# A change to a kernel

A Trainium2 kernel in raw Bass. Each change is traced through the code before it is run; then its result is given, and at the end why.

## The inputs

From the reference program:

~~~python
kernel_name = 'mk_vit_tower_d2_tok_img768_r4_ec25e6'
~~~

The reference program's inputs, by name, type and shape:

~~~text
x: float32 [16, 3, 96, 96]
L0_tok_ln1_g: float32 [768]
L0_tok_ln1_b: float32 [768]
L0_tok_W: float32 [768, 192]
L0_tok_b: float32 [192]
L0_tok_ln2_g: float32 [192]
L0_tok_ln2_b: float32 [192]
L0_tok_cls_token: float32 [192]
L0_tok_pos_embed: float32 [1, 37, 192]
L0_attn_log_slope: float32 [12]
L0_attn_Wq: float32 [192, 192]
L0_attn_Wk: float32 [192, 192]
L0_attn_Wv: float32 [192, 192]
L0_attn_Wo: float32 [192, 192]
L0_attn_Wg1: float32 [192, 16]
L0_attn_Wg2: float32 [16, 192]
L0_attn_ln_w: float32 [192]
L0_attn_ln_b: float32 [192]
L0_ffn_norm1_w: float32 [192]
L0_ffn_w_qkv: float32 [192, 1152]
L0_ffn_w_out: float32 [768, 192]
L0_ffn_norm2_w: float32 [192]
L0_ffn_w_router: float32 [192, 16]
L0_ffn_w_gate_up: float32 [16, 192, 768]
L0_ffn_w_down: float32 [16, 384, 192]
L1_attn_w_qkv: float32 [576, 192]
L1_attn_g_qkv: float32 [192]
L1_attn_w_proj: float32 [192, 192]
L1_attn_g_proj: float32 [192]
L1_ffn_gate_weight: float32 [8, 192]
L1_ffn_gate_bias: float32 [8]
L1_ffn_w1: float32 [8, 128, 192]
L1_ffn_w2: float32 [8, 192, 128]
L1_ffn_w3: float32 [8, 128, 192]
L1_ffn_sw1: float32 [128, 192]
L1_ffn_sw2: float32 [192, 128]
L1_ffn_sw3: float32 [128, 192]
~~~

## The kernel

This version passes the check below. Parts that the changes do not touch are left out, as marked.

~~~python
from contextlib import ExitStack
import numpy as np
import concourse.bass as bass
from concourse import mybir
ALU = mybir.AluOpType
ACT = mybir.ActivationFunctionType
AX = mybir.AxisListType
F32 = mybir.dt.float32
BF16 = mybir.dt.bfloat16
U32 = mybir.dt.uint32
IMAGES = 16
PATCHES = 36
SEQ = PATCHES + 1
PER_TILE = 3
ROWS = PER_TILE * SEQ
TILES = -(-IMAGES // PER_TILE)
GROUP = 3
GROUPS = TILES // GROUP
COLS = GROUP * ROWS
TOKENS = IMAGES * SEQ
PITCH = 112
PADDED = TILES * PITCH
E = 192
KH = E // 2
KT = E - 128
WIDE = 128 + 2 * KT
PD = 768
PCH = PD // 128
HEADS = 12
# ... lines 30 to 34 left out
EXPERTS1, FF1 = 8, 128
MASKED = -1e30
TERN_K, TERN_V, TERN_OUT, TERN_ALL = 256, 512, 512 + E, 512 + 2 * E
# ... lines 38 to 41 left out
BLOCKS = (ASSIGNED + EXPERTS0 * (BLOCK - 1)) // BLOCK
OVERFLOW = BLOCKS - EXPERTS0
MORE = -(-TOKENS // BLOCK) - 1
SLOTS = BLOCKS * BLOCK
STAGES = {"first": range(EXPERTS0 + 3), "late": range(EXPERTS0 + 3, BLOCKS)}
# ... lines 47 to 51 left out
CONST_AT = {}
# ... lines 53 to 57 left out
LN_PATCH, LN_EMBED, LN_H0, LN_DECAY, LN_H1, RMS_GQA, RMS_MOE, LN_H2, RMS_TERN, RMS_PROJ, LN_H3 = range(11)
# ... lines 59 to 76 left out
def vit_tower(nc, consts, patches, patch_cols, w_patch, ln1_gb, rows_e, pos_rows, cls_rows, slopes, wqk1, wv1, wo1, wg1, wg2,
              norm_wide, wqk2, wv2, wout2, wrouter0, w_gate_up, w_down, w_tern, g_tern, w_gate1, gate_bias,
              w13, w2, out):
    with ExitStack() as ctx:
        S = Semaphores(nc, ctx)
        def sb(name, shape, dt=F32):
            return ctx.enter_context(nc.sbuf_tensor(name, shape, dt))
        c_sb = sb("consts_sb", [128, CONST_WIDTH])
        xs_dram = nc.dram_tensor("xs_dram", (PADDED, WIDE), F32, kind="Internal").ap()
        ys_dram = nc.dram_tensor("ys_dram", (2 * PADDED + SLOTS, E), F32, kind="Internal").ap()
# ... lines 87 to 106 left out
        wr1_sb = sb("wr1_sb", [128, 2, EXPERTS1])
# ... lines 108 to 110 left out
        def const(name, rows=128):
            at, width = CONST_AT[name]
# ... lines 113 to 118 left out
        half_neg = sb("half_neg", [ROWS, TILES])
# ... lines 120 to 133 left out
        patch_all = part(area_a, 0, PITCH, "t n", t=TILES, n=PD)
        patch_x = patch_all[0:ROWS]
        w13_all = part(area_a, 0, 128, "e n", e=EXPERTS1 + 1, n=3 * FF1)
        w13_wide, w13_tall = w13_all[:, :, 0:2 * FF1], w13_all[:, :, 2 * FF1:]
        patch_t = part(area_b, 0, 128, "g c n", g=GROUPS, c=PCH, n=COLS)
        w2_sb = part(area_b, 0, FF1, "e n", e=EXPERTS1 + 1, n=E)
        stats = sb("stats", [ROWS, TILES, 2, 6])
# ... lines 141 to 149 left out
        x_t = sb("x_t", [128, 2, TILES * ROWS])
# ... lines 151 to 156 left out
        PB = 3
# ... lines 158 to 161 left out
        pos_all, cls_all = (area_e[0:PITCH, (PCH + n) * E:(PCH + n + 1) * E] for n in range(2))
# ... lines 163 to 175 left out
        q2_mixed = part(area_e, PB * HEADS * ROWS, 128, "x i h s", x=2, i=TILES * PER_TILE, h=3, s=SEQ)
# ... lines 177 to 183 left out
        rsum = sb("rsum", [ROWS, TILES, HEADS])
        o2_t = part(area_b, 0, 128, "c n", c=PCH, n=TILES * ROWS)
# ... lines 186 to 191 stand in the diff
        slot_id, slot_tmp, slot_blank, source_u, dest_u = (
            part(area_d, TILES * BLOCK + 4 * TILES * BLOCKS + n * BLOCKS, 128, "n", n=BLOCKS) for n in range(5))
# ... lines 194 to 207 left out
        rt = [sb(f"rt{n}", [ROWS, TILES, EXPERTS0]) for n in range(6)]
        rden = sb("rden", [ROWS, TILES, 2])
        XB, YB = 8, 3
# ... lines 211 to 214 left out
        yb = part(area_c, XB * WIDE + 512 + 4 * FF0, 128, "s n", s=YB, n=E)
        yg_all = part(area_c, 8 * TILES * ROWS - 2 * TILES * E, PITCH, "k t n", k=2, t=TILES, n=E)
        yg = yg_all[0:ROWS]
        xr_all = part(area_d, 2 * TILES * E, PITCH, "t n", t=TILES, n=WIDE)
# ... lines 219 to 234 left out
        dq_wide = [part(area, at, 128, "i h s", i=GROUP * PER_TILE, h=3, s=SEQ)
                   for area, at in ((area_b, (EXPERTS1 + 1) * E + 2 * COLS), (area_e, 6500))]
# ... lines 237 to 242 left out
        o3_c = part(area_b, (EXPERTS1 + 1) * E, 128, "s n", s=2, n=COLS)
        o3 = o_rows
        comb1 = rt[5][:, :, 0:EXPERTS1]
        psum = [ctx.enter_context(nc.psum_tensor(f"slot{n}", [128, 2, 512], F32)) for n in range(RING)]
        def by_tile(slot, width=E, rows=ROWS):
            return slot[:].rearrange("p b (s x) -> p (b s) x", s=2)[0:rows, 0:GROUP, 0:width]
        def tile_cols(t):
            return slice(t * ROWS, (t + 1) * ROWS)
        def group_tiles(g):
            return range(g * GROUP, (g + 1) * GROUP)
        def gt(g):
            return slice(g * GROUP, (g + 1) * GROUP)
        def gcols(g, n=COLS):
            return slice(g * COLS, g * COLS + n)
        def on_tiles(ap, n=GROUP):
            return ap.unsqueeze(1).to_broadcast([ap.shape[0], n, ap.shape[1]])
        def along(ap, n):
            return ap.unsqueeze(2).to_broadcast([ap.shape[0], ap.shape[1], n])
        slot_of = {}
        ring = {"uses": 0, "freed": [[] for _ in range(RING)]}
        def take(pe, key, *freed_by):
            n = ring["uses"] % RING
            for s, value in ring["freed"][n]:
                pe.wait_ge(S[s], value)
            ring["freed"][n] = list(freed_by)
            ring["uses"] += 1
            slot_of[key] = psum[n]
            return psum[n]
# ... lines 271 to 278 left out
        WHOLE = [min(GROUP, TOKENS // ROWS - g * GROUP) for g in range(GROUPS)]
        WHOLE_ROWS = TOKENS // ROWS * ROWS
        def whole_tiles(g):
            at = g * COLS
            return out[at:at + WHOLE[g] * ROWS, :].rearrange("(t p) n -> p t n", p=ROWS)
# ... lines 284 to 289 stand in the diff
            mm, tr = nc.tensor.matmul, nc.tensor.transpose
            def busy(bank, products):
                for _ in range(products):
                    mm(bank, ident_bf[:], on_tiles(ident_bf[:], 4), start=True, stop=True)
            def rows_to_columns(src, g, key, ready, *freed_by):
                slot = take(pe, key, *freed_by)
                for c, rows in enumerate((128, KT)):
                    for i, t in enumerate(group_tiles(g)):
# ... lines 298 to 300 left out
            def half(n):
                return slice(KT * n, KT * n + KT)
            def project_rows(lhs, w, g, key, ready, *freed_by):
                slot = take(pe, key, *freed_by)
                for i, t in enumerate(group_tiles(g)):
                    for c in range(2):
                        last = mm(by_tile(slot, w.shape[2])[:, i, :], lhs[:, c, tile_cols(t)], w[:, c, :],
                                  start=(c == 0), stop=(c == 1))
                last.then_inc(S[ready], 1)
            def project_split(lhs, w, g, key, ready, *freed_by):
                slot = take(pe, key, *freed_by)
                tiles = by_tile(slot, w.shape[2])
                for i, t in enumerate(group_tiles(g)):
                    mm(tiles[:, i, :], lhs[:, 0, tile_cols(t)], w[:, 0, :], start=(i % 2 == 0), stop=False,
                       skip_group_check=True)
                for i, side in ((0, half(0)), (2, half(1)), (1, half(0))):
                    last = mm(tiles[:, i, :], lhs[side, 1, tile_cols(g * GROUP + i)], w[side, 1, :], start=False, stop=True,
                              skip_group_check=True)
                last.then_inc(S[ready], 1)
            pe.wait_ge(S["ln1_loaded"], 16)
            pe.wait_ge(S["w_patch_loaded"], 16)
            slot = take(pe, "embed_rows", ("bias_rows_ready", 1))
            for c in range(PCH):
                mm(slot[0:ROWS, 0, 0:E], ln1_sb[:, 1, c:c + 1].to_broadcast([128, ROWS]), wp_sb[:, c, :],
# ... lines 325 to 327 left out
            for c in range(PCH):
                last = mm(slot[0:ROWS, 1, 0:E], ones[:, 0:ROWS], wg_patch[:, c, :], start=(c == 0), stop=(c == PCH - 1))
            last.then_inc(S["w_sums_done"], 1)
            for g in range(GROUPS):
                pe.wait_ge(S[f"patch_cols{g}"], 16)
                slot = take(pe, ("embed", g), ("embed_biased", g + 1))
                for i in range(GROUP):
                    for c in range(PCH):
                        last = mm(by_tile(slot)[:, i, :], patch_t[:, g, c, i * ROWS:(i + 1) * ROWS], wg_patch[:, c, :],
# ... lines 337 to 341 left out
            for g in range(GROUPS):
                pe.wait_ge(S["x_normed"], g + 1)
# ... lines 344 to 376 left out
            def decay_values(t):
                slot = take(pe, ("decay_out", t), ("o1_gated", t + 1))
                pe.wait_ge(S["energy_decayed"], 2 * t + 2)
                for m in range(3):
                    for j in range(4):
                        at = t * E + (4 * m + j) * HD1
# ... lines 383 to 395 left out
            for t in range(TILES):
                pe.wait_ge(S["qk1_silu"], 3 * (t // GROUP) + 3)
# ... lines 398 to 424 left out
            for g in range(GROUPS):
                pe.wait_ge(S["x_normed"], 2 + g + 1)
# ... lines 427 to 437 left out
            def masked_scores2(t):
                slot = take(pe, ("score2", t), ("below_max2", t + 1))
                images = images_of(t)
                for b in range(2):
# ... lines 442 to 445 left out
                    mm(masked, ident_bf[0:ROWS, 0:ROWS], on_tiles(causal_bf[:], 2 * images), start=True, stop=False,
                       skip_group_check=True)
# ... lines 448 to 467 left out
            def attend2(t):
# ... lines 469 to 473 left out
                for i in range(images_of(t)):
                    v = v2_image(t * PER_TILE + i)
                    at = slice(i * SEQ, (i + 1) * SEQ)
# ... lines 477 to 489 left out
            pe.wait_ge(S["o2_t_blank"], 2)
            for t in range(TILES):
                pe.wait_ge(S["qk2_rotated"], 4 * (t // GROUP) + 4)
                masked_scores2(t)
                if t >= 3:
                    pe.wait_ge(S["v2_copied"], (t - 3) // GROUP + 1)
# ... lines 496 to 509 left out
            for g in range(GROUPS):
                pe.wait_ge(S["x_normed"], 4 + g + 1)
# ... lines 512 to 569 left out
            mm(slot[:, 0, 0:2], ones[0:KH, :], tern_abs[:], start=True, stop=True).then_inc(S["tern_sum_done"], 1)
            def run_blocks(when):
# ... lines 572 to 578 left out
                def block_up(n):
# ... lines 580 to 582 left out
                    for m in range(FF0 // 128):
                        for side in range(2):
                            at = side * FF0 + m * 128
                            mm(slot[:, side, m * BLOCK:(m + 1) * BLOCK], up_wide[n % HELD][:, at:at + 128],
                               xb_t[:, n % 2, 0, :], start=(m == 0), stop=False, skip_group_check=True)
                    for m in range(FF0 // 128):
                        for side in range(2):
                            half = slice(KT * side, KT * side + KT)
# ... lines 591 to 614 left out
            late = late_needed(pe)
# ... lines 616 to 627 left out
            def project_ints(g):
# ... lines 629 to 638 left out
                for x in range(2):
                    slot = take(pe, ("qk3", g, x), ("qk3_scaled", 2 * g + x + 1))
                    for b in range(2):
                        for c in range(2):
                            at = b * TERN_K + x * 128
# ... lines 644 to 656 left out
            def attend3(t):
# ... lines 658 to 660 left out
                for i in range(images_of(t)):
                    for m in range(3):
                        for j in range(4):
                            head = 4 * m + j
                            triple, q_at = head // 3, head % 3 * SEQ
                            at = (t * PER_TILE + i) * V3 + head * (HD1 + 1)
                            last = mm(slot[32 * j:32 * j + 32, 0, m * ROWS + i * SEQ:m * ROWS + (i + 1) * SEQ],
                                      v3_flat[0:rows, at:at + 32],
# ... lines 669 to 671 left out
            def turn_back3(t):
                rows = images_of(t) * SEQ
                pe.wait_ge(S["o3_columns"], t + 1)
                slot = take(pe, ("o3_rows", t), ("o3_scaled", t + 1))
# ... lines 676 to 679 left out
            for t in range(TILES):
                if t == 1:
                    project_ints(1)
                pe.wait_ge(S["qk3_scaled"], 2 * (t // GROUP) + 2)
# ... lines 684 to 686 left out
                if t >= 2:
                    pe.wait_ge(S["v3_edges"], 2)
                    pe.wait_ge(S["v3_scaled"], (t - 2) // GROUP + 1)
# ... lines 690 to 707 left out
            order = [EXPERTS1] + list(range(EXPERTS1))
            shared = []
            for g in range(GROUPS):
                pe.wait_ge(S["x_normed"], 6 + g + 1)
                rows_to_columns(xn, g, ("x4_t", g), "x_turned", ("x_t_ready", 8 + 2 * g + 2))
                if not shared:
                    shared = take_up(0)
                pe.wait_ge(S["x_t_ready"], 8 + 2 * g + 1)
# ... lines 716 to 723 stand in the diff
                feed_down(n - 1, w2_sb[:, order[n - 1]].unsqueeze(1), 1, n)
        @block.sync
        def _(sp):
            def load(dst, src, sem):
                sp.dma_start(dst, src).then_inc(S[sem], 16)
            first = CONST_AT["is_patch"][0] + 1
            load(wp_sb[:], w_patch.rearrange("(c p) e -> p c e", p=128), "w_patch_loaded")
            load(ln1_sb[:], ln1_gb, "ln1_loaded")
            load(patch_t[:, 0], patch_cols[0], "patch_cols0")
            for t in group_tiles(0):
                load(patch_all[:, t, :], patches[t], "patch_loaded0")
            load(re_all[:], rows_e, "rows_loaded")
            load(patch_t[:, 1], patch_cols[1], "patch_cols1")
            load(c_sb[:, 0:first], consts[:, 0:first], "ident_loaded")
            load(pos_all, pos_rows, "pos_loaded")
            load(cls_all, cls_rows, "pos_loaded")
            for t in group_tiles(1):
                load(patch_all[:, t, :], patches[t], "patch_loaded1")
            load(c_sb[:, first:], consts[:, first:], "consts_loaded")
            load(slope_all[:], slopes, "slopes_loaded")
            load(wqk1_all[:], wqk1, "w_attn1_loaded")
            load(wv1_sb[:], wv1, "w_attn1_loaded")
            load(wo1_sb[:], wo1, "w_attn1_loaded")
            load(wg1_sb[:], wg1, "w_attn1_loaded")
            load(wg2_sb[:], wg2, "w_attn1_loaded")
            load(nwide_sb[:], norm_wide, "norm_cols_loaded")
            load(wqk2_all[:], wqk2, "w_attn2_loaded")
            load(wv2_sb[:], wv2, "w_attn2_loaded")
            load(wout2_sb[:], wout2.rearrange("(c p) n -> p c n", p=128), "w_attn2_loaded")
            load(wr0_sb[:], wrouter0, "w_attn2_loaded")
            load(wt_sb[:], w_tern.rearrange("(c p) n -> p c n", p=KH), "w_tern_loaded")
            load(gt_all[:], g_tern, "g_tern_loaded")
            load(wr1_sb[:], w_gate1, "w_ff1_loaded")
            load(gb_all[:], gate_bias, "w_ff1_loaded")
            tail = (TILES - 1) * PITCH + TOKENS - (TILES - 1) * ROWS
            for k in range(2):
                rows = ys_dram[k * PADDED + tail:(k + 1) * PADDED, :]
                load(rows, patches[TILES - 1, PITCH - rows.shape[0]:, 0:E], "ys_blanked")
                edges = ys_dram[k * PADDED:k * PADDED + tail // PITCH * PITCH, :].rearrange("(t p) n -> t p n", p=PITCH)
                load(edges[:, ROWS, :], patches[0:TILES - 1, ROWS, 0:E], "ys_blanked")
            def expert_of(b):
                return b if b < EXPERTS0 else overflow_expert[b - EXPERTS0]
            def load_up(n):
                if n >= HELD:
                    sp.wait_ge(S["block_up"], 2 * (n - HELD + 1))
                load(held[n % HELD][:, 0:UP_WIDTH], w_gate_up[expert_of(n)], f"block_up_loaded{n % HELD}")
            def load_down(n):
                if n >= HELD:
                    sp.wait_ge(S["block_down"], n - HELD + 1)
                load(down_w[n % HELD], w_down[expert_of(n)].rearrange("(c p) n -> p c n", p=128),
                     f"block_down_loaded{n % HELD}")
            def load_blocks(blocks):
# ... lines 776 to 784 stand in the diff
            load_blocks(range(2, HELD))
            for g in range(GROUPS):
                sp.wait_ge(S["x_normed"], 4 + g + 1)
                rows = xs_dram[g * GROUP * PITCH:(g + 1) * GROUP * PITCH, :]
                sp.wait_ge(S["rows_doubled"], g + 1)
                sp.dma_start(rows.rearrange("(t p) n -> p t n", p=PITCH), xr_all[:, gt(g), :]).then_inc(S["rows_out"], 16)
            sp.wait_ge(S["slots_ready"], 1)
            late = late_needed(sp)
            overflow_expert = [sp.value_load(over_u[0:1, n:n + 1], min_val=0, max_val=EXPERTS0 - 1) for n in range(OVERFLOW)]
            load_blocks(STAGES["first"][HELD:])
            all_stored(sp, "first")
            with sp.If(late):
                load_blocks(STAGES["late"])
# ... lines 798 to 807 stand in the diff
                sp.wait_ge(S["ff_added"], GROUPS * (EXPERTS1 + 1) - (GROUPS - 1 - g))
                for p, q in ((0, 96), (96, ROWS)):
                    sp.dma_start(whole_tiles(g)[p:q], h[3][p:q, g * GROUP:g * GROUP + WHOLE[g], :]).then_inc(S["stored"], 16)
            sp.wait_ge(S["stored"], 16 * (2 * GROUPS + 2))
        @block.gpsimd
        def _(pool):
            def power(norm, g):
                pool.wait_ge(S["norm_var"], nth(norm, g))
                nc.gpsimd.tensor_tensor(rstd[:, norm, gt(g)], ve[:, norm, gt(g)], half_neg[:, gt(g)],
                                        ALU.pow).then_inc(S["norm_rstd"], 1)
            nc.gpsimd.memset(v1_wide[:, TILES * E:], 0.0).then_inc(S["v1_edge"], 1)
            nc.gpsimd.memset(ones_bf[:], 1.0)
# ... lines 820 to 825 stand in the diff
            pool.wait_ge(S["pos_loaded"], 32)
            pool.wait_ge(S["ident_loaded"], 16)
# ... lines 828 to 837 left out
            for norm in (LN_PATCH, LN_EMBED, LN_H0):
                power(norm, 1)
            pool.wait_ge(S["consts_loaded"], 16)
# ... lines 841 to 851 stand in the diff
                power(norm, 0)
            cos = const("cos").rearrange("p (a s) -> p a s", a=2)
            for g in range(GROUPS):
                for u in range(4):
# ... lines 856 to 865 left out
                            raw[:, n % 2, b, 0:cols].rearrange("p (i s) -> p i s", s=SEQ),
                            cos[:, u // 3, :].unsqueeze(1).to_broadcast([128, cols // SEQ, SEQ]), ALU.mult)
# ... lines 868 to 876 stand in the diff
                    if n < blocks.stop:
                        if n >= XB:
# ... lines 879 to 885 left out
                for n in blocks:
                    gather(n + XB)
                    pool.wait_ge(S["block_out"], n + 1)
# ... lines 889 to 897 stand in the diff
            for g in range(GROUPS):
                power(RMS_TERN, g)
# ... lines 900 to 903 left out
        def _(act):
            fn = nc.scalar.activation
            act.wait_ge(S["consts_loaded"], 16)
            act.wait_ge(S["slopes_loaded"], 16)
            for hd in range(HEADS):
                last = fn(decay[:, hd % 4, hd // 4, :], const("ahead", ROWS), ACT.Exp, scale=slope_sb[:, hd:hd + 1])
            last.then_inc(S["decay_exp"], 1)
            def columns(key, n, g, dst, ready, norm=None):
# ... lines 912 to 914 left out
                fn(dst[:, 0, gcols(g)], slot[:, 0, 0:COLS], ACT.Copy, scale=scale[0]).then_inc(S[ready], 1)
                act.wait_ge(S["x_turned"], 2 * n)
                for side in range(2):
                    last = fn(dst[KT * side:KT * side + KT, 1, gcols(g)], slot[0:KT, 1, 0:COLS], ACT.Copy, scale=scale[1])
                last.then_inc(S[ready], 1)
            for g in range(GROUPS):
                columns(("x0_t", g), g + 1, g, x_t, "x_t_ready")
                act.wait_ge(S["g1_done"], g + 1)
                fn(g1_t[:, gcols(g)], slot_of[("g1", g)][0:KH, 0, 0:COLS], ACT.Copy).then_inc(S["g1_copied"], 1)
                for m in range(3):
                    act.wait_ge(S["qk1_done"], 3 * g + m + 1)
                    fn(qk1[:, :, m, gcols(g)], slot_of[("qk1", g, m)][:, :, 0:COLS], ACT.Silu).then_inc(S["qk1_silu"], 1)
                act.wait_ge(S["v1_done"], g + 1)
                fn(v1[:, gt(g), :], by_tile(slot_of[("v1", g)]), ACT.Silu).then_inc(S["v1_silu"], 1)
                for u, parts in enumerate((slice(0, 2), slice(2, 3))):
                    act.wait_ge(S["gate1_done"], 2 * g + u + 1)
                    fn(gate1[:, parts, gcols(g)], slot_of[("gate1", g, u)][:, 0:2 - u, 0:COLS], ACT.Tanh,
                       scale=0.5).then_inc(S["gate1_tanh"], 1)
            act.wait_ge(S["norm_cols_loaded"], 16)
            for g in range(GROUPS):
                columns(("x1_t", g), 2 + g + 1, g, x_t, "x_t_ready", norm=0)
                for u in range(4):
# ... lines 937 to 942 left out
                    fn(raw[:, n % 2, :, 0:cols], slot_of[("qk2", g, u)][:, :, 0:cols], ACT.Copy).then_inc(S["qk2_raw"], 1)
                act.wait_ge(S["v2_done"], g + 1)
                src = by_tile(slot_of[("v2", g)])
                for i, t in enumerate(group_tiles(g)):
                    for n in range(images_of(t)):
                        last = fn(v2_image(t * PER_TILE + n), src[:, i, :], ACT.Copy, scale=const("image", ROWS)[:, n:n + 1])
                last.then_inc(S["v2_copied"], 1)
            def exps2(t):
                act.wait_ge(S["below_max2"], t + 1)
                p = p2[:, t % PB, :, 0:images_of(t) * SEQ]
                fn(p, p, ACT.Exp).then_inc(S["probs"], 2)
# ... lines 954 to 960 left out
            def columns2(t):
# ... lines 962 to 965 left out
                fn(dst, heads[:, :, :, 0:rows], ACT.Copy).then_inc(S["o2_t_ready"], 1)
            def turned_probs3(t):
# ... lines 968 to 971 left out
                fn(pt3[0:rows, t % PB].rearrange("p q n -> p (q n)"), slot_of[("probs_t3", t)][0:rows, 0, 0:4 * ROWS],
# ... lines 973 to 984 left out
            for g in range(GROUPS):
                act.wait_ge(S["norm_rstd"], nth(RMS_MOE, g))
                for t in group_tiles(g):
                    last = fn(xr[:, t, E:WIDE], hh[:, t, 128:E], ACT.Copy, scale=rstd[:, RMS_MOE, t:t + 1])
# ... lines 989 to 991 left out
            fn(pair_w[:, 1, :], rt[0][:, :, 0], ACT.Exp).then_inc(S["router_exp"], 1)
            def run_blocks(when):
                blocks = STAGES[when]
                def block_columns(n):
# ... lines 996 to 998 left out
                    for c in range(2):
                        last = fn(xb_t[:, n % 2, c, :], slot_of[(when, "turned", n)][:, 0, c * BLOCK:(c + 1) * BLOCK],
# ... lines 1001 to 1003 left out
                for n in blocks:
# ... lines 1005 to 1009 left out
                    fn(sb_silu[:, n % 2, :], slot_of[(when, "up", n)][:, 0, 0:3 * BLOCK],
                       ACT.Silu).then_inc(S["block_silu"], 1)
# ... lines 1012 to 1019 stand in the diff
                    act.wait_ge(S["ff_hidden"], n - 1)
                for g in range(GROUPS):
# ... lines 1022 to 1027 stand in the diff
                for c in range(2):
                    last = fn(q_int_t[:, c, gcols(g)].rearrange("p (i x) -> p i x", x=ROWS),
                              view[0:KH, c, 0:3 * 112].rearrange("p (i x) -> p i x", x=112)[:, :, 0:ROWS], ACT.Copy)
                last.then_inc(S["ints_t_ready"], 1)
            def scales_and_values(g):
# ... lines 1033 to 1036 left out
                fn(dq[:, gcols(g, cols)], src, ACT.Copy)
                for n in range(3):
                    last = fn(dq_wide[g][:, 0:cols // SEQ, n, :], src.rearrange("p (i s) -> p i s", s=SEQ), ACT.Copy,
# ... lines 1040 to 1043 left out
                src = by_tile(slot_of[("v3", g)])
                for i, t in enumerate(group_tiles(g)):
                    for n in range(images_of(t)):
                        last = fn(v3[:, t * PER_TILE + n, :, 0:HD1], src[:, i, :].rearrange("p (k d) -> p k d", k=HEADS),
                                  ACT.Copy, scale=v3_scale[:, t, n:n + 1])
                last.then_inc(S["v3_scaled"], 1)
            def columns3(t):
# ... lines 1051 to 1054 left out
                fn(o3_c[:, t % 2, :].rearrange("p (m n) -> p m n", m=3)[:, :, 0:rows],
# ... lines 1056 to 1058 left out
            for t in range(TILES):
                act.wait_ge(S["below_max"], t + 1)
                p = p3[:, t % PB, :, 0:images_of(t) * SEQ]
                fn(p, p, ACT.Exp).then_inc(S["probs"], 1)
# ... lines 1063 to 1067 left out
                    columns3(t - 2)
            turned_probs3(TILES - 1)
            columns3(TILES - 2)
# ... lines 1071 to 1083 stand in the diff
            rest = out[WHOLE_ROWS:TOKENS, :]
            for p, q in ((0, 32), (32, TOKENS - WHOLE_ROWS)):
                act.dma_start(rest[p:q], h[3][p:q, TILES - 1, :]).then_inc(S["stored"], 16)
        @block.vector
        def _(dve):
            v = nc.vector
            link = {"n": 0}
            def after(ins):
                link["n"] += 1
                ins.then_inc(S["dve_step"], 1)
                dve.wait_ge(S["dve_step"], link["n"])
            def statistics(norm, g, src, square=False, pieces=1, rms=None, plain=True, begun=0):
                width = src.shape[2] // pieces
                for i, t in enumerate(group_tiles(g)):
                    if i < begun:
                        continue
                    for p in range(pieces):
                        last = v.bn_stats(stats[:, t, p, :], src[:, i, p * width:(p + 1) * width])
                after(last)
                for t in group_tiles(g):
                    last = v.bn_aggr(mv[:, norm, t, :], stats[:, t, 0:pieces, :].rearrange("p a b -> p (a b)"))
                after(last)
                if square:
                    after(v.tensor_tensor(vt[:, norm, gt(g)], mv[:, norm, gt(g), 0], mv[:, norm, gt(g), 0], ALU.mult))
                    v.scalar_tensor_tensor(ve[:, norm, gt(g)], vt[:, norm, gt(g)], EPS[norm], mv[:, norm, gt(g), 1],
                                           ALU.add, ALU.add).then_inc(S["norm_var"], 1)
                if rms is not None:
                    v.tensor_scalar(ve[:, rms, gt(g)], mv[:, norm, gt(g), 1], 1.0 + EPS[rms], EPS[norm] * EPS[rms],
                                    ALU.mult, ALU.add).then_inc(S["norm_var"], 1)
                if not square and plain:
                    v.tensor_scalar(ve[:, norm, gt(g)], mv[:, norm, gt(g), 1], EPS[norm], None,
                                    ALU.add).then_inc(S["norm_var"], 1)
            def normalise(norm, g, dst, src, centre=True, rms=None):
                scale = norm if rms is None else rms
                dve.wait_ge(S["norm_rstd"], nth(scale, g))
                for i, t in enumerate(group_tiles(g)):
# ... lines 1120 to 1130 left out
            dve.wait_ge(S["patch_loaded0"], 16 * GROUP)
            statistics(LN_PATCH, 0, patch_x[:, gt(0), :], pieces=2)
            dve.wait_ge(S["w_sums_done"], 1)
            dve.wait_ge(S["rows_loaded"], 16)
            v.tensor_copy(w_sums[:], slot_of["embed_rows"][0:ROWS, 1, 0:E])
            v.tensor_tensor(bias_rows[:], slot_of["embed_rows"][0:ROWS, 0, 0:E], re_sb[:, 0, :],
                            ALU.add).then_inc(S["bias_rows_ready"], 1)
# ... lines 1138 to 1145 stand in the diff
                for t in group_tiles(g):
                    last = v.scalar_tensor_tensor(y0[:, t, :], w_sums[:], mean_back[:, t:t + 1], bias_rows[:],
# ... lines 1148 to 1150 left out
                for i, t in enumerate(group_tiles(g)):
                    last = v.scalar_tensor_tensor(y0[:, t, :], by_tile(slot_of[("embed", g)])[:, i, :],
                                                  rstd[:, LN_PATCH, t:t + 1], y0[:, t, :], ALU.mult, ALU.add)
                last.then_inc(S["embed_biased"], 1)
                dve.wait_ge(S["embed_biased"], g + 1)
                statistics(LN_EMBED, g, y0[:, gt(g), :])
                dve.wait_ge(S["embed_rows"], 3)
                after(normalise(LN_EMBED, g, z0[:, gt(g), :], y0[:, gt(g), :]))
                after(v.tensor_tensor(z0[:, gt(g), :], z0[:, gt(g), :], on_tiles(gm_rows[:]), ALU.mult))
                v.tensor_tensor(h[0][:, gt(g), :], z0[:, gt(g), :], on_tiles(add_rows[:]),
# ... lines 1161 to 1166 stand in the diff
            flat = decay[:].rearrange("p j m n -> p (j m) n")
            v.tensor_tensor(flat, flat, on_tiles(keep, HEADS), ALU.mult).then_inc(S["decay_ready"], 1)
            dve.wait_ge(S["decay_ready"], 1)
            def gated(t):
                dve.wait_ge(S["decay_out_done"], t + 1)
                dve.wait_ge(S["gate1_tanh"], 2 * (t // GROUP) + 2)
                v.scalar_tensor_tensor(o1_c[:, :, tile_cols(t)], gate1[:, :, tile_cols(t)], 1.0,
# ... lines 1174 to 1184 left out
            def decay_norm_statistics(g):
                dve.wait_ge(S["attn1_done"], g + 1)
                statistics(LN_DECAY, g, by_tile(slot_of[("attn1", g)]))
            def h1_and_statistics(g):
                last = normalise(LN_DECAY, g, z0[:, gt(g), :], by_tile(slot_of[("attn1", g)]))
# ... lines 1190 to 1195 left out
                statistics(LN_H1, g, h[1][:, gt(g), :], rms=RMS_GQA)
            def gqa_rows(g):
                normalise(LN_H1, g, xn[:, gt(g), :], h[1][:, gt(g), :], rms=RMS_GQA).then_inc(S["x_normed"], 1)
            def x2_rows(g):
                normalise(LN_H1, g, x2[:, gt(g), :], h[1][:, gt(g), :]).then_inc(S["x2_ready"], 1)
            for t in range(TILES):
                if t == GROUP + 1:
                    decay_norm_statistics(0)
                decayed(t)
                if t == GROUP + 1:
# ... lines 1206 to 1208 left out
                if t == GROUP + 1:
# ... lines 1210 to 1244 left out
            dve.wait_ge(S["o2_t_blank"], 1)
# ... lines 1246 to 1255 left out
            def negative_max(n, unit, src, per):
                dve.wait_ge(S["score_done"], 2 * n + unit + 1)
                at = 6 * unit
# ... lines 1259 to 1292 left out
            def out_rows2(t):
                dve.wait_ge(S["attn2_done"], t + 1)
                v.tensor_tensor(hh[:, t, :], slot_of[("attn2", t)][0:ROWS, 0, 0:E], x2[:, t, :], ALU.add).then_inc(
# ... lines 1296 to 1305 left out
            for g in range(GROUPS):
# ... lines 1307 to 1309 left out
                dve.wait_ge(S["hh_ready"], GROUP * (g + 1))
                statistics(RMS_MOE, g, hh[:, gt(g), :], square=True)
                normalise(RMS_MOE, g, xr[:, gt(g), 0:E], hh[:, gt(g), :], centre=False).then_inc(S["x_normed"], 1)
            for g in range(GROUPS):
                dve.wait_ge(S["logits0_done"], g + 1)
                v.tensor_copy(lg[:, gt(g), :], by_tile(slot_of[("logits0", g)], EXPERTS0)).then_inc(S["logits0_copied"], 1)
# ... lines 1316 to 1329 left out
            v.tensor_tensor(rt[0][:, :, 0:1], top[:, :, 1:2], top[:, :, 0:1], ALU.subtract).then_inc(S["top0_ready"], 1)
# ... lines 1331 to 1348 left out
            last.then_inc(S["ranks_used"], 1)
            dve.wait_ge(S["ranks_used"], 1)
            after(v.tensor_tensor(rt[2][:], rt[2][:], rt[3][:], ALU.add))
            for k in range(2):
                last = v.tensor_tensor(hot[:, k], hot[:, k], rt[2][:], ALU.mult)
            after(last)
            after(v.tensor_reduce(slot_f[:].rearrange("p k t o -> p (k t) o"), hot[:].rearrange("p k t e -> p (k t) e"),
                                  AX.X, ALU.add))
# ... lines 1357 to 1374 left out
            v.tensor_scalar(slot_tmp[:], slot_id[:], PADDED + 0.5, float(PADDED), ALU.is_gt, ALU.mult)
# ... lines 1376 to 1381 left out
            after(v.tensor_scalar(rden[:, :, 0], pair_w[:, 1, :], 1.0, None, ALU.add))
            after(v.reciprocal(pair_w[:, 0, :], rden[:, :, 0]))
# ... lines 1384 to 1386 left out
            for n, cols in enumerate((slice(0, TERN_OUT), slice(TERN_OUT, TERN_ALL))):
                v.tensor_reduce(tern_abs[:, n:n + 1], wt_sb[:, :, cols], AX.XY, ALU.add,
                                apply_absolute_value=True).then_inc(S["tern_summed"], 1)
            dve.wait_ge(S["tern_sum_done"], 1)
            for n, count in enumerate((3 * E * E, E * E)):
# ... lines 1392 to 1395 left out
            after(v.reciprocal(tern_scale[:], tern_mean[:]))
            for n, cols in enumerate((slice(0, TERN_OUT), slice(TERN_OUT, TERN_ALL))):
                last = v.tensor_scalar(tern_f[:, :, cols], wt_sb[:, :, cols], tern_scale[0:KH, n:n + 1], MAGIC,
                                       ALU.mult, ALU.add)
# ... lines 1400 to 1405 stand in the diff
                    if n < blocks.stop:
                        dve.wait_ge(S["block_up"], 2 * n + 2)
# ... lines 1408 to 1410 left out
                        v.tensor_tensor(hid_t[:, n % 2].rearrange("p c n -> p (c n)"), sb_silu[:, n % 2, :],
                                        slot_of[(when, "up", n)][:, 1, 0:3 * BLOCK], ALU.mult).then_inc(S["block_hidden"], 1)
                    if n > blocks.start:
                        dve.wait_ge(S["block_down"], n)
                        if n > YB:
                            dve.wait_ge(S[f"block_stored{(n - 1) % YB}"], 16 * ((n - 1) // YB))
                        v.tensor_copy(yb[:, (n - 1) % YB, :], slot_of[(when, "down", n - 1)][:, 0, 0:E]).then_inc(
                            S["block_out"], 1)
            dve.wait_ge(S["slots_ready"], 1)
            late = late_needed(dve)
            run_blocks("first")
            with dve.If(late):
                run_blocks("late")
            dve.wait_ge(S["h2_base"], 2)
            def hidden(n, buffer, piece):
                dve.wait_ge(S["ff_silu"], n + 1)
                dve.wait_ge(S["ff_up"], 2 * n + 2)
                for g in range(GROUPS):
                    cols = gcols(g, live_cols(g))
                    last = v.tensor_tensor(hid[:, buffer, piece, cols], silu_buf[:, n % 2, cols],
                                           slot_of[("ff", n, 1)][:, g, 0:live_cols(g)], ALU.mult)
                last.then_inc(S["ff_hidden"], 1)
            def add_expert(n, dst, weight):
                for g in range(GROUPS):
                    dve.wait_ge(S["ff_down"], GROUPS * n + g + 1)
                    for i, t in enumerate(group_tiles(g)):
                        rows = min(ROWS, TOKENS - t * ROWS)
                        last = v.scalar_tensor_tensor(dst[0:rows, t, :], by_tile(slot_of[("down", n, g)], rows=rows)[:, i, :],
                                                      weight(t, rows), dst[0:rows, t, :], ALU.mult, ALU.add)
                    last.then_inc(S["ff_added"], 1)
            def gained(g, norm, src, gain, centre):
                for i, t in enumerate(group_tiles(g)):
# ... lines 1443 to 1448 left out
                return v.tensor_reduce(amax[:, gt(g), 0:1], qa[:, gt(g), :], AX.X, ALU.max, apply_absolute_value=True)
            def quantise(g, n, scale):
# ... lines 1451 to 1453 left out
                after(v.reciprocal(amax[:, gt(g), 2:3], amax[:, gt(g), 1:2]))
# ... lines 1455 to 1461 left out
            def h2_rows(g):
                dve.wait_ge(S[f"tokens_back{g}"], 32)
# ... lines 1464 to 1500 left out
            def below_max3(t):
# ... lines 1502 to 1515 left out
                after(v.tensor_reduce(top_neg, src, AX.X, ALU.max, negate=True))
                v.tensor_tensor(dst, src, top_neg.unsqueeze(3).to_broadcast([ROWS, 2, groups, SEQ]),
                                ALU.add).then_inc(S["below_max"], 1)
            def scaled3(t):
# ... lines 1520 to 1522 left out
                after(v.reciprocal(rsum[0:rows, t, :], src[:, :, HD1]))
                v.tensor_tensor(o3[0:rows, t, :].rearrange("p (i d) -> p i d", d=HD1), src[:, :, 0:HD1],
                                along(rsum[0:rows, t, :], HD1), ALU.mult).then_inc(S["o3_scaled"], 1)
# ... lines 1526 to 1538 left out
            statistics(RMS_PROJ, 0, o3[:, gt(0), :], square=True)
# ... lines 1540 to 1542 left out
            def h3_rows(g):
                dve.wait_ge(S["attn3_done"], g + 1)
                src = by_tile(slot_of[("attn3", g)])
                for i, t in enumerate(group_tiles(g)):
# ... lines 1547 to 1550 left out
                statistics(LN_H3, g, h[3][:, gt(g), :])
# ... lines 1552 to 1557 left out
            statistics(RMS_PROJ, 1, o3[:, gt(1), :], square=True)
            after(gained(1, RMS_PROJ, o3[:, gt(1), :], 1, centre=False))
            quantised_projection(1)
            h3_rows(0)
# ... lines 1562 to 1568 stand in the diff
            after(v.tensor_tensor(rt[0][:, :, 0:8], score, on_tiles(gb_sb[:], TILES), ALU.add))
            pairs = rt[0][:, :, 0:8].rearrange("p t (g e) -> p t g e", e=2)
            after(v.memset(rt[1][:], MASKED))
            after(v.tensor_tensor(rt[1][:, :, 0:4], pairs[:, :, :, 0], pairs[:, :, :, 1], ALU.add))
            def two_largest(values, width, hot):
                for t in range(TILES):
                    last = v.max(top[:, t, :], values[:, t, 0:8])
                after(last)
                for t in range(TILES):
                    last = v.max_index(top_i[:, t, :], top[:, t, :], values[:, t, 0:8])
                after(last)
                after(v.tensor_copy(top_f[:], top_i[:, :, 0:2]))
                numbers = on_tiles(const("iota", ROWS)[:, 0:width], TILES)
                v.tensor_tensor(hot, numbers, along(top_f[:, :, 0], width), ALU.is_equal)
# ... lines 1583 to 1606 stand in the diff
    c = np.zeros((128, CONST_WIDTH), np.float32)
    def put(name, value):
        at, width = CONST_AT[name]
        c[:value.shape[0], at:at + width] = value.reshape(value.shape[0], width)
# ... lines 1611 to 1614 left out
    same = r[:, None] // SEQ == r[None, :] // SEQ
    back = r[:, None] - r[None, :]
    put("causal", np.where(np.arange(SEQ)[None, :] <= r[:, None] % SEQ, 0.0, MASKED))
# ... lines 1618 to 1631 left out
    ids = 1 + PADDED * np.arange(2)[None, :, None] + PITCH * np.arange(TILES)[None, None, :] + n[:, None, None]
# ... lines 1633 to 1635 left out
    put("spare", 1 + 2 * PADDED + BLOCK * np.arange(BLOCKS)[None, :] + n[:, None])
# ... lines 1637 to 1645 left out
def kernel(**inputs):
# ... lines 1647 to 1649 left out
    x = a["x"].reshape(IMAGES, 3, 6, 16, 6, 16).transpose(0, 2, 4, 1, 3, 5).reshape(IMAGES, PATCHES, PD)
    patches = np.zeros((TILES * PER_TILE, SEQ, PD), np.float32)
    patches[:IMAGES, 1:] = x
    patch_cols = patches.reshape(GROUPS, COLS, PCH, 128).transpose(0, 3, 2, 1)
    def channels_first(w):
        return w.reshape(16, 16, 3, -1).transpose(2, 0, 1, 3).reshape(PD, -1)
# ... lines 1656 to 1718 left out
~~~

## The check

Each version is built for the chip and then run in the instruction-level simulator with its race detector on. The run must end, and the outputs must be finite and agree with the reference within bounds. A version can fail by a data race, a semaphore race, a deadlock, NaN or inf, wrong values, a read of memory that it has not written, or a refusal by the build. The simulator fills memory that was never written with NaN and refuses most reads of bytes that still belong to an earlier tile. The race detector takes semaphore waits and drains, with what follows from them, as order. Queue order serves between TensorE's matmuls and transposes, except in the row-tile case below; on another engine it does not order a compute instruction's write after an earlier compute instruction's read, whatever the distance. It also counts as data races, when nothing orders them, two engines on one PSUM bank and 32-partition quadrant, reads included; two matmuls from different row tiles of one tiling mode into one bank and quadrant; and two Pool instructions in which different Q7 cores both read or both write the same 16 partitions, the cores being counted from each operand's start partition. A wait on an engine's compute instruction covers its earlier compute instructions. Most reads of SBUF or PSUM bytes last written under another tensor's name are refused, padding included.

## Change 1, to the kernel above

~~~diff
--- before.py
+++ after.py
@@ -186,6 +186,7 @@
         hh = z0
         m_t = x_t
         lg = sb("lg", [ROWS, TILES, EXPERTS0])
+        table_first = sb("table_first", [1, 1])
         top = sb("top", [ROWS, TILES, 8])
         top_i = sb("top_i", [ROWS, TILES, 8], U32)
         top_f = sb("top_f", [ROWS, TILES, 2])
@@ -284,6 +285,13 @@
         def late_needed(engine):
             used = engine.value_load(used_u[0:1, 0:1], min_val=0, max_val=OVERFLOW)
             return used > len(STAGES["first"]) - EXPERTS0
+        def all_stored(engine, when):
+            for n in range(YB):
+                engine.wait_ge(S[f"block_stored{n}"], 16 * len(range(STAGES[when].stop)[n::YB]))
+        def tokens_back(engine, k, g):
+            at = k * PADDED + g * GROUP * PITCH
+            engine.dma_start(yg_all[:, k, gt(g), :], ys_dram[at:at + GROUP * PITCH, :].rearrange(
+                "(t p) n -> p t n", p=PITCH)).then_inc(S[f"tokens_back{g}"], 16)
         block = ctx.enter_context(nc.Block())
         @block.tensor
         def _(pe):
@@ -716,8 +724,14 @@
                 up_wide_pass(shared, order[0], g)
                 pe.wait_ge(S["x_t_ready"], 8 + 2 * g + 2)
                 up_tall_pass(shared, order[0], g)
-            for g in range(GROUPS):
-                project_split(x_t, wr1_sb, g, ("logits1", g), "logits1_done", ("logits1_sigmoid", g + 1))
+                if g == 0:
+                    logits = take(pe, "logits1", ("logits1_sigmoid", GROUPS))
+                for c in range(2):
+                    for i, t in enumerate(group_tiles(g)):
+                        side = half(0) if c else slice(0, 128)
+                        last = mm(logits[0:ROWS, g, i * EXPERTS1:(i + 1) * EXPERTS1], x_t[side, c, tile_cols(t)],
+                                  wr1_sb[side, c, :], start=(c == 0 and i == 0), stop=(c == 1), skip_group_check=True)
+                last.then_inc(S["logits1_done"], 1)
             for n in range(1, EXPERTS1 + 2):
                 if n <= EXPERTS1:
                     feed_up(n, order[n])
@@ -776,9 +790,6 @@
                 for n in blocks:
                     load_up(n)
                     load_down(n)
-            def all_stored(engine, when):
-                for n in range(YB):
-                    engine.wait_ge(S[f"block_stored{n}"], 16 * len(range(STAGES[when].stop)[n::YB]))
             sp.wait_ge(S["attn1_done"], GROUPS)
             load_blocks(range(2))
             sp.wait_ge(S["attended"], TILES)
@@ -798,10 +809,7 @@
                 all_stored(sp, "late")
             sp.wait_ge(S["ys_blanked"], 64)
             for g in range(GROUPS):
-                for k in range(2):
-                    at = k * PADDED + g * GROUP * PITCH
-                    load(yg_all[:, k, gt(g), :],
-                         ys_dram[at:at + GROUP * PITCH, :].rearrange("(t p) n -> p t n", p=PITCH), f"tokens_back{g}")
+                tokens_back(sp, 0, g)
             load(w13_all[:], w13, "w_ff1_loaded")
             load(w2_sb[:], w2.rearrange("e p n -> p e n"), "w_ff1_loaded")
             for g in range(GROUPS):
@@ -820,6 +828,7 @@
             nc.gpsimd.memset(hot_bf[:, TILES, :], 0.0)
             nc.gpsimd.memset(half_neg[:], -0.5)
             nc.gpsimd.memset(ones[:], 1.0).then_inc(S["pool_consts"], 1)
+            nc.gpsimd.memset(q2_mixed[:], 0.0).then_inc(S["o2_t_blank"], 1)
             pool.wait_ge(S["pool_consts"], 1)
             power(LN_PATCH, 0)
             pool.wait_ge(S["rows_loaded"], 16)
@@ -841,11 +850,10 @@
             nc.gpsimd.tensor_copy(causal_bf[:], const("causal", ROWS))
             nc.gpsimd.tensor_copy(before_bf[:], const("before"))
             nc.gpsimd.tensor_copy(ident_bf[:], ident).then_inc(S["masks_made"], 1)
-            for g in range(GROUPS):
-                pool.wait_ge(S["h0_ready"], g + 1)
+            pool.wait_ge(S["x_normed"], GROUPS)
+            for g in range(GROUPS):
                 nc.gpsimd.tensor_tensor(h[1][:, gt(g), :], h[0][:, gt(g), :], on_tiles(re_sb[:, 4, :]),
                                         ALU.add).then_inc(S["h0_shifted"], 1)
-            nc.gpsimd.memset(q2_mixed[:], 0.0).then_inc(S["o2_t_blank"], 1)
             pool.wait_ge(S["embed_done"], GROUPS)
             nc.gpsimd.memset(o2_t[:, :, TOKENS:], 0.0).then_inc(S["o2_t_blank"], 1)
             for norm in (LN_DECAY, RMS_GQA, LN_H1):
@@ -868,9 +876,6 @@
                     last.then_inc(S["qk2_cos"], 1)
             for g in range(GROUPS):
                 power(RMS_MOE, g)
-            for g in range(GROUPS):
-                nc.gpsimd.tensor_tensor(h[2][:, gt(g), :], h[1][:, gt(g), :], hh[:, gt(g), :],
-                                        ALU.add).then_inc(S["h2_base"], 1)
             def route_blocks(when):
                 blocks = STAGES[when]
                 def gather(n):
@@ -889,9 +894,10 @@
                     nc.gpsimd.indirect_dma_start(
                         ys_dram, bass.IndirectOffsetOnAxis(ap=dest_u[:, n:n + 1], axis=0),
                         yb[:, n % YB, :], None).then_inc(S[f"block_stored{n % YB}"], 16)
+            pool.wait_ge(S["ranks_used"], 1)
+            late = late_needed(pool)
             pool.wait_ge(S["rows_out"], 16 * GROUPS)
             pool.wait_ge(S["slots_ready"], 1)
-            late = late_needed(pool)
             route_blocks("first")
             with pool.If(late):
                 route_blocks("late")
@@ -1012,8 +1018,13 @@
             act.wait_ge(S["slots_ready"], 1)
             late = late_needed(act)
             run_blocks("first")
+            all_stored(act, "first")
             with act.If(late):
                 run_blocks("late")
+                all_stored(act, "late")
+            act.wait_ge(S["ys_blanked"], 64)
+            for g in range(GROUPS):
+                tokens_back(act, 1, g)
             def silu(n):
                 act.wait_ge(S["ff_up"], 2 * n + 1)
                 if n >= 2:
@@ -1022,6 +1033,10 @@
                     last = fn(silu_buf[:, n % 2, gcols(g, live_cols(g))], slot_of[("ff", n, 0)][:, g, 0:live_cols(g)],
                               ACT.Silu)
                 last.then_inc(S["ff_silu"], 1)
+            def sigmoid(g):
+                act.wait_ge(S["logits1_done"], g + 1)
+                fn(lg[:, gt(g), 0:EXPERTS1], slot_of["logits1"][0:ROWS, g, 0:GROUP * EXPERTS1].rearrange(
+                    "p (t e) -> p t e", e=EXPERTS1), ACT.Sigmoid).then_inc(S["logits1_sigmoid"], 1)
             def int_columns(n, g):
                 act.wait_ge(S["ints_turned"], n + 1)
                 view = slot_of[("ints_t", n)][:].bitcast(BF16)
@@ -1071,13 +1086,13 @@
             columns3(TILES - 1)
             for g in range(GROUPS):
                 int_columns(2 + g, g)
+            fn(table_first[:], half_neg[0:1, 0:1], ACT.Sigmoid)
             for g in range(GROUPS):
                 columns(("x4_t", g), 6 + g + 1, g, x_t, "x_t_ready")
+                if g:
+                    sigmoid(0)
+            sigmoid(1)
             silu(0)
-            for g in range(GROUPS):
-                act.wait_ge(S["logits1_done"], g + 1)
-                fn(lg[:, gt(g), 0:EXPERTS1], by_tile(slot_of[("logits1", g)], EXPERTS1),
-                   ACT.Sigmoid).then_inc(S["logits1_sigmoid"], 1)
             for n in range(1, EXPERTS1 + 1):
                 silu(n)
             act.wait_ge(S["ff_added"], GROUPS * (EXPERTS1 + 1))
@@ -1138,8 +1153,7 @@
             dve.wait_ge(S["bias_rows_ready"], 1)
             for g in range(GROUPS):
                 if g:
-                    dve.wait_ge(S["patch_loaded1"], 16 * GROUP)
-                    statistics(LN_PATCH, 1, patch_x[:, gt(1), :], pieces=2)
+                    statistics(LN_PATCH, 1, patch_x[:, gt(1), :], pieces=2, begun=1)
                 dve.wait_ge(S["norm_rstd"], nth(LN_PATCH, g))
                 after(v.scalar_tensor_tensor(mean_back[:, gt(g)], mv[:, LN_PATCH, gt(g), 0], -1.0, rstd[:, LN_PATCH, gt(g)],
                                              ALU.mult, ALU.mult))
@@ -1161,6 +1175,10 @@
                                 ALU.add).then_inc(S["h0_ready"], 1)
                 dve.wait_ge(S["h0_ready"], g + 1)
                 statistics(LN_H0, g, h[0][:, gt(g), :])
+                if g == 0:
+                    dve.wait_ge(S["patch_loaded1"], 16 * GROUP)
+                    for p in range(2):
+                        v.bn_stats(stats[:, GROUP, p, :], patch_x[:, GROUP, p * PD // 2:(p + 1) * PD // 2])
                 normalise(LN_H0, g, xn[:, gt(g), :], h[0][:, gt(g), :]).then_inc(S["x_normed"], 1)
             dve.wait_ge(S["decay_exp"], 1)
             keep = const("keep", ROWS)
@@ -1400,6 +1418,8 @@
             after(last)
             after(v.tensor_scalar(tern_f[:], tern_f[:], MAGIC, 1.0, ALU.subtract, ALU.min))
             v.tensor_scalar(tern[:], tern_f[:], -1.0, None, ALU.max).then_inc(S["tern_ready"], 1)
+            for g in range(GROUPS):
+                v.tensor_tensor(h[2][:, gt(g), :], h[1][:, gt(g), :], hh[:, gt(g), :], ALU.add).then_inc(S["h2_base"], 1)
             def run_blocks(when):
                 blocks = STAGES[when]
                 for n in range(blocks.start, blocks.stop + 1):
@@ -1562,7 +1582,6 @@
             normalise(LN_H3, 0, xn[:, gt(0), :], h[3][:, gt(0), :]).then_inc(S["x_normed"], 1)
             h3_rows(1)
             normalise(LN_H3, 1, xn[:, gt(1), :], h[3][:, gt(1), :]).then_inc(S["x_normed"], 1)
-            hidden(0, 0, 0)
             dve.wait_ge(S["w_ff1_loaded"], 64)
             dve.wait_ge(S["logits1_sigmoid"], 2)
             score = lg[:, :, 0:EXPERTS1]
@@ -1583,24 +1602,28 @@
                 after(v.tensor_tensor(rt[3][:, :, 0:width], numbers, along(top_f[:, :, 1], width), ALU.is_equal))
                 after(v.tensor_tensor(hot, hot, rt[3][:, :, 0:width], ALU.add))
             two_largest(rt[1][:], 4, rt[2][:, :, 0:4])
-            in_group = rt[4][:, :, 0:8].rearrange("p t (g e) -> p t g e", e=2)
-            v.tensor_copy(in_group[:, :, :, 0], rt[2][:, :, 0:4])
-            after(v.tensor_copy(in_group[:, :, :, 1], rt[2][:, :, 0:4]))
-            v.tensor_tensor(rt[1][:, :, 0:8], rt[0][:, :, 0:8], rt[4][:, :, 0:8], ALU.mult)
-            after(v.tensor_scalar(rt[5][:, :, 0:8], rt[4][:, :, 0:8], -MASKED, MASKED, ALU.mult, ALU.add))
-            after(v.tensor_tensor(rt[1][:, :, 0:8], rt[1][:, :, 0:8], rt[5][:, :, 0:8], ALU.add))
-            two_largest(rt[1][:], 8, rt[2][:, :, 0:8])
-            after(v.tensor_tensor(rt[4][:, :, 0:8], rt[2][:, :, 0:8], score, ALU.mult))
-            after(v.tensor_reduce(rden[:, :, 0:1], rt[4][:, :, 0:8], AX.X, ALU.add))
-            after(v.tensor_scalar(rden[:, :, 0:1], rden[:, :, 0:1], 1e-6, None, ALU.add))
-            after(v.reciprocal(rden[:, :, 1:2], rden[:, :, 0:1]))
-            after(v.tensor_tensor(comb1, rt[4][:, :, 0:8], along(rden[:, :, 1], 8), ALU.mult))
+            def weights_of_experts():
+                in_group = rt[4][:, :, 0:8].rearrange("p t (g e) -> p t g e", e=2)
+                v.tensor_copy(in_group[:, :, :, 0], rt[2][:, :, 0:4])
+                after(v.tensor_copy(in_group[:, :, :, 1], rt[2][:, :, 0:4]))
+                v.tensor_tensor(rt[1][:, :, 0:8], rt[0][:, :, 0:8], rt[4][:, :, 0:8], ALU.mult)
+                after(v.tensor_scalar(rt[5][:, :, 0:8], rt[4][:, :, 0:8], -MASKED, MASKED, ALU.mult, ALU.add))
+                after(v.tensor_tensor(rt[1][:, :, 0:8], rt[1][:, :, 0:8], rt[5][:, :, 0:8], ALU.add))
+                two_largest(rt[1][:], 8, rt[2][:, :, 0:8])
+                after(v.tensor_tensor(rt[4][:, :, 0:8], rt[2][:, :, 0:8], score, ALU.mult))
+                after(v.tensor_reduce(rden[:, :, 0:1], rt[4][:, :, 0:8], AX.X, ALU.add))
+                after(v.tensor_scalar(rden[:, :, 0:1], rden[:, :, 0:1], 1e-6, None, ALU.add))
+                after(v.reciprocal(rden[:, :, 1:2], rden[:, :, 0:1]))
+                after(v.tensor_tensor(comb1, rt[4][:, :, 0:8], along(rden[:, :, 1], 8), ALU.mult))
+            hidden(0, 0, 0)
             for n in range(1, EXPERTS1 + 2):
                 if n <= EXPERTS1:
                     hidden(n, n % 2, 0)
                 if n == 1:
                     add_expert(0, h[3], lambda t, rows: 1.0)
                 else:
+                    if n == 2:
+                        weights_of_experts()
                     dve.wait_ge(S["ff_added"], GROUPS * (n - 1))
                     add_expert(n - 1, h[3], lambda t, rows: comb1[0:rows, t, n - 2:n - 1])
 def constants():
~~~

### Trace

1. The diff, in order.
   - `table_first`, a [1,1] SBUF tensor.
   - `all_stored` and `tokens_back` become shared helpers.
   - PE: both logits groups go into one slot, bank `g`, inside the shared-expert loop.
   - SP: `all_stored` is removed as a local; SP returns only k=0.
   - Pool: the `q2_mixed` memset moves to the start; `h0_shifted` waits on `x_normed`; `h2_base` is removed; `late_needed(pool)` moves behind `ranks_used`.
   - ACT: `all_stored`, `ys_blanked` and the k=1 return; `sigmoid(g)`; a table preload.
   - DVE: early bn_stats of tile 3; `h2_base` added; `hidden(0)` and the expert weights deferred.

2. `table_first`: 4 bytes more per partition; no total can be formed. It is only written. Its input `half_neg` is memset by Pool, ahead of every `power`. ACT has waited on `norm_rstd` for RMS_MOE long before, so the bytes are written and ordered.

3. Return DMAs. `tokens_back(sp, 0, g)` and `tokens_back(act, 1, g)` each add 16 to `tokens_back{g}`, and DVE waits for 32. Could 32 be met while one is unfinished? Two increments of 16 are the whole total, so 32 means both landed.
   - Is ACT's DMA ordered after the scatters? `all_stored(act, "first")` waits for every `block_stored{n}` count, and the late branch adds its own wait. `ys_blanked` 64 covers the blanking loads.
   - `yg_all` begins in area_c at 5328 - 2304 = 3024, so k=1 covers 4176 to 5328. With FF0 = 384, from `3 * BLOCK` hidden pieces, `yb` covers 4096 to 4672. The k=1 return therefore lands on `yb`, whose readers are the scatters just waited for; the hidden buffers lie upstream of them.
   - Can late scatters meet ACT's first-stage wait early? DVE waits for a `yb` row's earlier store before refilling it, so counts on each semaphore come in order.

4. Can ACT's new wait hang? The first-stage stores need Pool, DVE, PE, SP's weight loads and ACT's own first-stage work, all issued before the wait. DVE runs `n` to `blocks.stop` inclusive, so the last `block_out` comes without the late branch. No cycle.

5. Logits on PE. For g=0: `logits = take(...)`; then c=0, i=0 has start=True, clearing bank 0 over the four quadrants of 111 rows. i=1 and i=2 write columns 8:16 and 16:24 with clear bits, so they overwrite. c=1 adds with K=64 from partitions 0:64. g=1 repeats in bank 1. The Trainium skill's PSUM page says `first_mm` clears only the bank it writes, so group 0 survives. Do row tiles clash? The passes are K=128 and K=64 at row 0; the second half is not used, so no two row tiles of one mode meet.
   - Operands: `x_t_ready` 8+2g+2 was waited just above, covering both sides. `wr1_sb` shares `w_ff1_loaded` with w13, which the shared pass already needs; that wait itself is in a left-out line.

6. Ring. With two-bank slots, at most four exist. Relative order: x4_t0, two shared slots, logits, x4_t1, expert 1's two, then down. With four, x4_t1 waits for `x_t_ready` 10, from ACT's first `columns`. The next user of the logits slot waits for `logits1_sigmoid` 2. ACT runs columns 0, columns 1, sigmoid 0, sigmoid 1, silu 0. Sigmoid 1 needs `logits1_done` 2, which PE gives before any wait on ACT's silu. No cycle. Sigmoid 0 reads bank 0 while PE may write bank 1, so no collision.

7. DVE tail. It waits for `logits1_sigmoid` 2, does the first `two_largest`, then `hidden(0)`. PE's wait for `ff_hidden` 1 cannot block the sigmoids, already past. n=1: hidden(1), add expert 0 with 1.0. n=2: hidden(2), `weights_of_experts()`, then add_expert(1) reading `comb1[..., 0]`. The function ends in `after`, so comb1 is complete. `hidden` and `add_expert(0)` touch no rt, top or lg bytes. n=9 reads column 7, the last.

8. Early statistics. At g=0 DVE waits `patch_loaded1` 48, three loads, and writes `stats[:, 3, 0:2]` from columns 0:384 and 384:768. At g=1, `begun=1` skips tile 3 and covers 4 and 5; `after(last)` on the later bn_stats covers the early pair. `statistics(LN_H0, 0)` writes tiles 0 to 2 only, so nothing overwrites tile 3. `norm_var` gains no increment, so `nth` holds.

9. Pool start. `q2_mixed` occupies area_e 3996 to 7992. Could an embedding buffer lie there? Printed `pos_all` and `cls_all` end at (6+2)*192 = 1536. Most other area_e parts are left out, and the printed lines show no embedding buffer on those bytes. It remains the first `o2_t_blank` increment, so DVE's wait for 1 still means it.
   - `x_normed` 2 is incremented by DVE after both `h0_ready`, so h[0] is complete; the LN_H0 powers for g=1 precede this wait on Pool, and x_normed does not need `h0_shifted`.

10. `h2_base` on DVE. hh was waited through `hh_ready` 6, and h[1] was read in `statistics(LN_H1)`, after its writes. Both increments precede DVE's own wait for 2. `tensor_tensor` on two SBUF operands from partition 0 is legal.

11. `late_needed(pool)` behind `ranks_used`. Is `used_u` written by then? The original read followed `slots_ready`. The writing line is left out, in 1331-1348 or 1357-1374. `ranks_used` follows the count and offset work, and a wait on it covers earlier DVE instructions; if the write comes later, the load would be unordered or unwritten. Nothing printed shows that.

12. Forecast: no printed line yields a fault. The riskiest new access is Pool's `used_u` read, closed by `ranks_used` only if the left-out write precedes it; next is ACT's write over `yb`, closed by `all_stored(act, ...)`. A pass is expected.

Verdict before the run: it passes the check (chance of passing: 73 in 100).

### Result

The version passed the check. It also gave the right result on a Trainium2 chip.

## Why change 1 passed

A near version failed with a data race:

~~~text
PsumBankConflict: PSUM bank conflict (core 0): PE WRITE(slot2) and the earlier PE WRITE(slot2) both use PSUM bank 4, partitions 0-31, and nothing orders them: the earlier instruction is PE instruction #1357 and engine PE is only synchronized with PE instructions through #1349. PSUM collision: two Tensor Engine matmuls from different row tiles (stationary operands at SBUF partitions 0 and 64, tiling mode 64x128) write the same PSUM bank quadrant (partitions 0-110 and 0-110) without ordering. The PE array runs different row tiles of one tiling mode concurrently; on trn2 this is NRT error 1004 (PSUM_COLLISION) at 4 or more fp32 columns per matmul and silently wrong sums at 1-2 columns.
[cut]
~~~

From that version to this one:

~~~diff
--- before.py
+++ after.py
@@ -729,5 +729,5 @@
                 for c in range(2):
                     for i, t in enumerate(group_tiles(g)):
-                        side = half(i % 2) if c else slice(0, 128)
+                        side = half(0) if c else slice(0, 128)
                         last = mm(logits[0:ROWS, g, i * EXPERTS1:(i + 1) * EXPERTS1], x_t[side, c, tile_cols(t)],
                                   wr1_sb[side, c, :], start=(c == 0 and i == 0), stop=(c == 1), skip_group_check=True)
~~~

The easiest place to break is the accumulation of both logits groups into one PSUM slot. For group `g`, all three tiles write `logits[0:ROWS, g, ...]`, so they share one bank and the same quadrants. The c=1 pass has K=64, and its row tile comes from where its stationary slice starts.

The line `side = half(0) if c else slice(0, 128)` starts every c=1 matmul at partition 0, so no two row tiles meet. The near version's `half(i % 2)` put i=1 at partition 64 between two matmuls at 0. The message says exactly that: partitions 0 and 64, mode 64x128, PSUM bank 4, `PE WRITE(slot2)`, unordered. It gives instruction #1357 and synchronization through #1349; that the pair is the i=0 and i=1 (or i=1 and i=2) matmul of c=1 is likely.

The rule, from the message and the Trainium skill's PSUM page, is that different row tiles of one tiling mode must not write one bank and quadrant at once, and queue order does not serve there. The old `project_split` also used `half(1)`, but only for i=2, which `by_tile` puts in the second bank; i=0 and i=1, both in the first, took `half(0)`. The near version's matmuls are 8 columns wide, in the range where the message gives error 1004 on trn2; that version has no chip run shown.

The trace in hindsight. The forecast was right. Step 5 decided it: it asked whether row tiles clash and closed that on K=128 and K=64 at row 0 with "the second half is not used", which is the line that differs in the near version. The result settles the doubt of steps 11 and 12 over `used_u` behind `ranks_used`, and for the simulator the area_e placement of `q2_mixed` in step 9. Those steps rested on left-out lines, as did the `w_ff1_loaded` wait in step 5 and the slot order inside `take_up` in step 6.

To carry over. When matmuls that used alternate partition halves are packed into one PSUM bank, check the start partition of each stationary slice: all of one tiling mode that share a bank and quadrant unordered must lie in one row tile.
